# Start-up of the first stage: order of the opening loads, the weight preparation and the first adjacency cast on the sync, scalar and vector engines

A Trainium2 kernel in raw Bass, reviewed for correctness before it was run.

## The reference

~~~python
import numpy as np
import jax
import jax.numpy as jnp
def _softmax(x, axis=-1):
    return jax.nn.softmax(x, axis=axis)
def _gelu(x):
    return jax.nn.gelu(x, approximate=True)
def _silu(x):
    return jax.nn.silu(x)
def _sigmoid(x):
    return jax.nn.sigmoid(x)
def _layernorm(x, axis=-1, eps=1e-05):
    m = jnp.mean(x, axis=axis, keepdims=True)
    v = jnp.var(x, axis=axis, keepdims=True)
    return (x - m) / jnp.sqrt(v + eps)
def _scatter_add(tgt, idx, src, axis=0):
    return tgt.at[idx].add(src)
def _segment_sum(src, seg, n):
    return jax.ops.segment_sum(src, seg, n)
kernel_name = 'mk_adj_ffn_d1_adj_r2_b9e5c7'
def setup_inputs(seed: int=0):
    np.random.seed(seed)
    _w = jnp.asarray
    def _rec_inputs():
        import jax
        import jax.numpy as jnp
        _gk = jax.random.key(seed)
        x = -0.0002928 + 1 * jax.random.normal(jax.random.fold_in(_gk, 1), (2048, 512), jnp.float32)
        _a = jax.random.bernoulli(jax.random.fold_in(_gk, 2), 0.00390625, (2048, 2048))
        _a = jnp.logical_or(_a, jnp.swapaxes(_a, -1, -2))
        _a = jnp.logical_or(_a, jnp.eye(2048, dtype=bool))
        _af = _a.astype(jnp.float32)
        adj = _af
        return (x, adj)
    x, adj = _rec_inputs()
    def _L0_gnn_setup():
        import jax, jax.numpy as jnp
        import numpy as np
        N = 2048
        D_IN = 512
        H = 16
        DH = D_IN // H
        ALPHA = 0.2
        MASK_VAL = -65500.0
        key = jax.random.key(seed)
        ks = jax.random.split(key, 7)
        x = jax.random.normal(ks[0], (N, D_IN), dtype=jnp.float32)
        adj = jax.random.randint(ks[1], (N, N), 0, 2).astype(jnp.float32)
        s = 1.0 / np.sqrt(D_IN)
        W_seq = jax.random.normal(ks[2], (D_IN, D_IN), dtype=jnp.float32) * s
        a1 = jax.random.normal(ks[3], (DH,), dtype=jnp.float32) / np.sqrt(DH)
        a2 = jax.random.normal(ks[4], (DH,), dtype=jnp.float32) / np.sqrt(DH)
        W_out = jax.random.normal(ks[5], (D_IN, D_IN), dtype=jnp.float32) * s
        b_out = jax.random.normal(ks[6], (D_IN,), dtype=jnp.float32) * 0.01
        return {'x': x, 'adj': adj, 'W_seq': W_seq, 'a1': a1, 'a2': a2, 'W_out': W_out, 'b_out': b_out}
    _L0_gnn_all = _L0_gnn_setup()
    _L0_gnn_in = {k: v for k, v in _L0_gnn_all.items() if k in ('W_seq', 'a1', 'a2', 'W_out', 'b_out')}
    del _L0_gnn_all
    def _L0_ffn_setup():
        import jax, jax.numpy as jnp
        import numpy as np
        key = jax.random.key(seed)
        ks = jax.random.split(key, 6)
        B, S, D, F, E = (4, 1024, 512, 2048, 4)
        sd = 1.0 / np.sqrt(D)
        sf = 1.0 / np.sqrt(F)
        return {'x': jax.random.normal(ks[0], (B, S, D), jnp.float32), 'router_w': jax.random.normal(ks[1], (D, E), jnp.float32) * sd, 'w1': jax.random.normal(ks[2], (E, D, F), jnp.float32) * sd, 'b1': jnp.zeros((E, F), jnp.float32), 'w2': jax.random.normal(ks[3], (E, F, D), jnp.float32) * sf, 'b2': jnp.zeros((E, D), jnp.float32)}
    _L0_ffn_all = _L0_ffn_setup()
    _L0_ffn_in = {k: v for k, v in _L0_ffn_all.items() if k in ('router_w', 'w1', 'b1', 'w2', 'b2')}
    del _L0_ffn_all
    return {'x': x, 'adj': adj, 'L0_gnn_W_seq': _L0_gnn_in['W_seq'], 'L0_gnn_a1': _L0_gnn_in['a1'], 'L0_gnn_a2': _L0_gnn_in['a2'], 'L0_gnn_W_out': _L0_gnn_in['W_out'], 'L0_gnn_b_out': _L0_gnn_in['b_out'], 'L0_ffn_router_w': _L0_ffn_in['router_w'], 'L0_ffn_w1': _L0_ffn_in['w1'], 'L0_ffn_b1': _L0_ffn_in['b1'], 'L0_ffn_w2': _L0_ffn_in['w2'], 'L0_ffn_b2': _L0_ffn_in['b2']}
def reference(x, adj, L0_gnn_W_seq, L0_gnn_a1, L0_gnn_a2, L0_gnn_W_out, L0_gnn_b_out, L0_ffn_router_w, L0_ffn_w1, L0_ffn_b1, L0_ffn_w2, L0_ffn_b2):
    import jax
    import jax.numpy as jnp
    def _L0_gnn_ref(x, adj, W_seq, a1, a2, W_out, b_out):
        import jax, jax.numpy as jnp
        import numpy as np
        N = 2048
        D_IN = 512
        H = 16
        DH = D_IN // H
        ALPHA = 0.2
        MASK_VAL = -65500.0
        seq = (x @ W_seq).reshape(N, H, DH)
        score1 = jnp.einsum('nhd,d->hn', seq, a1)
        score2 = jnp.einsum('nhd,d->hn', seq, a2)
        scores = score1[:, :, None] + score2[:, None, :]
        scores = jax.nn.leaky_relu(scores, negative_slope=ALPHA)
        scores = scores + (1.0 - adj)[None, :, :] * MASK_VAL
        attn = jax.nn.softmax(scores, axis=-1)
        hidden = jnp.einsum('hij,jhd->ihd', attn, seq).reshape(N, D_IN)
        hidden = hidden @ W_out + b_out
        return jax.nn.elu(hidden)
    def _L0_ffn_ref(x, router_w, w1, b1, w2, b2):
        import jax, jax.numpy as jnp
        import numpy as np
        B, S, D = x.shape
        E = w1.shape[0]
        denom = jnp.arange(1, S + 1, dtype=x.dtype)[None, :, None]
        ctx = jnp.cumsum(x, axis=1) / denom
        logits = jnp.einsum('bsd,de->bse', ctx, router_w)
        probs = jax.nn.softmax(logits, axis=-1)
        idx = jnp.argmax(probs, axis=-1)
        gate = jnp.take_along_axis(probs, idx[..., None], axis=-1)
        onehot = jax.nn.one_hot(idx, E, dtype=x.dtype)
        y = jnp.zeros_like(x)
        for e in range(E):
            h = jax.nn.gelu(jnp.einsum('bsd,df->bsf', x, w1[e]) + b1[e])
            y_e = jnp.einsum('bsf,fd->bsd', h, w2[e]) + b2[e]
            y = y + onehot[..., e:e + 1] * y_e
        return gate * y
    x = x + _L0_gnn_ref(_layernorm(x, axis=-1), adj, L0_gnn_W_seq, L0_gnn_a1, L0_gnn_a2, L0_gnn_W_out, L0_gnn_b_out)
    x = x + _L0_ffn_ref(_layernorm(x, axis=-1)[None], L0_ffn_router_w, L0_ffn_w1, L0_ffn_b1, L0_ffn_w2, L0_ffn_b2)[0]
    return x
_drawn_inputs = setup_inputs
def setup_inputs(seed=0):
    import zlib
    import numpy as np
    out = dict(_drawn_inputs(seed))
    spreads = {'L0_ffn_b1': (0.0, 0.471), 'L0_ffn_b2': (0.0, 0.313)}
    factors = {}
    for name, (base, spread) in spreads.items():
        noise = np.random.default_rng([zlib.crc32(name.encode()), seed]).standard_normal(out[name].shape)
        drawn = base * np.exp(spread * noise) if base else spread * noise
        out[name] = jnp.asarray(drawn.astype(out[name].dtype))
    for name, factor in factors.items():
        out[name] = (out[name] * factor).astype(out[name].dtype)
    return out
~~~

## The kernel before

This version passed the check below.

Parts that the change does not touch are left out, as marked.

~~~python
import concourse.bass as bass
from concourse import mybir
from contextlib import ExitStack
def gat_moe_kernel(nc, x, adj, w_seq, a1, a2, w_out, b_out, router_w, w1, b1, w2, b2, out):
    fp32, fp16, bf16, i32 = mybir.dt.float32, mybir.dt.float16, mybir.dt.bfloat16, mybir.dt.int32
    ALU = mybir.AluOpType
    ACT = mybir.ActivationFunctionType
    X = mybir.AxisListType.X
    ds = bass.ds
    P = 128
    N, D = x.shape
    DH = a1.shape[0]
    H = D // DH
    NT = N // P
    KC = D // P
    C = DH + 1
    BD = 2 * C
    Q = 3
    ALPHA = 0.2
    EPS = 1e-5
    SCALE = 256.0
    UNSCALE = 1.0 / (SCALE * SCALE)
    STEEP = 2.0 ** 100
    PAIRS = H // 2
    HALF = NT // 2
    SLOTS = 6
    RING = 4
    G_RING = 8
    COMB_BASE = 1
    BD_STEPS = 8
    LOGITS_AT = 5
    EXP_AT = LOGITS_AT + 9
    ONEHOT_AT = EXP_AT + 7
    ROUTE_STEPS = ONEHOT_AT + 18
    FUSED = (5, 13)
    FUSED_LAST = (3, 8, 13)
    MADE = NT - len(FUSED)
    G_BASE = 2 * NT
    E, F = b1.shape
    FC = F // P
    SLOT = 2 * P
    TT = SLOT // P
    SLOTS_MOE = (N + E * (SLOT - 1)) // SLOT
    CH = 2 * KC
    W = D + 2
    HSCALE = 64.0
    ctx = ExitStack()
    with ctx:
# ... lines 49 to 113 left out
        at[0] = bd_region
        x_in = [sb(f"x_in{b}", [P, D], fp32) for b in range(2)]
        adj_in = [sb(f"adj_in{b}", [P, N], fp32) for b in range(2)]
        adj_b = [sb(f"adj_b{b}", [P, N], bf16) for b in range(2)]
        xs = [sb(f"xs{b}", [P, D], fp32) for b in range(2)]
        x_hl = [sb(f"x_hl{b}", [P, 2, D], fp16) for b in range(2)]
# ... lines 120 to 123 left out
        rstd = [sb(f"rstd{b}", [P, 1], fp32) for b in range(2)]
        degree = [sb(f"degree{b}", [P, 1], fp32) for b in range(2)]
        alone = [sb(f"alone{b}", [P, 1], fp32) for b in range(2)]
        wf = sb("wf", [P, KC, D], fp32)
# ... lines 128 to 211 left out
        psum = ctx.enter_context(nc.psum_tensor("psum", [P, 8, 512], fp32))
# ... lines 213 to 215 left out
        sorted_x = nc.dram_tensor("sorted_x", [SLOTS_MOE * SLOT, W], fp32, kind="Internal").ap()
        x1_dram = nc.dram_tensor("x1_dram", [N, D], fp32, kind="Internal").ap()
        s1_dram = nc.dram_tensor("s1_dram", [H, N], fp32, kind="Internal").ap()
        def sem(name):
            return ctx.enter_context(nc.semaphore(name))
        passed = sem("passed")
        consts, consts0 = sem("consts"), sem("consts0")
        x_loaded = [sem(f"x_loaded{b}") for b in range(2)]
        adj_loaded = [sem(f"adj_loaded{b}") for b in range(2)]
        wq_loaded, wo_loaded, a_loaded, bo_loaded = sem("wq_loaded"), sem("wo_loaded"), sem("a_loaded"), sem("bo_loaded")
        wprod_done = sem("wprod_done")
# ... lines 227 to 230 left out
        hi_done, lo_done, xtr_done, xT_done = (sem(n) for n in ("hi_done", "lo_done", "xtr_done", "xT_done"))
        cast_done, alone_done, amax_done, atr_done, adjT_a, adjT_v = (sem(n) for n in ("cast_done", "alone_done", "amax_done", "atr_done", "adjT_a", "adjT_v"))
        proj_done, s_done, vals_done, s_copied = (sem(n) for n in ("proj_done", "s_done", "vals_done", "s_copied"))
        factors, top_mm, factors_act = sem("factors"), sem("top_mm"), sem("factors_act")
# ... lines 235 to 269 left out
        def chain_apart(eng, s, ins, n):
            ins.then_inc(s, 1)
            wait_apart(eng, s, n)
        x_t = x.rearrange("(t p) d -> p t d", p=P)
        adj_t = adj.rearrange("(t p) n -> p t n", p=P)
        x1_t = x1_dram.rearrange("(t p) d -> p t d", p=P)
        sorted_x_t = sorted_x.rearrange("(s p) d -> p s d", p=P)
        def pipeline(eng, first, steady, ebbing, end, body):
            def turn(i, b, k):
                def tile(lag):
                    if isinstance(i, int):
                        t = i + lag
                        return (t, t % 2, t // 2) if 0 <= t < NT else None
                    return i + lag, (b + lag) % 2, k + (b + lag) // 2
                return tile
            for i in range(first, steady):
                body(i, turn(i, i % 2, i // 2))
            with eng.Fori(steady // 2, ebbing // 2) as k:
                for b in range(2):
                    body(None, turn(2 * k + b, b, k))
            for i in range(ebbing, end):
                body(i, turn(i, i % 2, i // 2))
        FIRST_STAGE = (-2, 4, NT - 2, NT + 1)
        LAST_STAGE = (-1, KC + 2, NT - 2, NT + 5)
        def slot_loop(eng, body):
            body(0, 0, 0, True)
            body(1, 1, 0, True)
            with eng.Fori(1, SLOTS_MOE // 2) as k:
                body(2 * k, 0, k, True)
                body(2 * k + 1, 1, k, True)
            assert SLOTS_MOE % 2
            body(SLOTS_MOE - 1, 0, SLOTS_MOE // 2, False)
        def multiply_weights(eng, i):
            return eng.tensor_tensor(wprod[i].rearrange("p c (h d) -> p (c h) d", d=DH), wf[:, :, :].rearrange("p c (h d) -> p (c h) d", d=DH),
                                     aw[:, i:i + 1, :].to_broadcast([P, KC * H, DH]), ALU.mult)
        def make_bd(eng, made, work, h, slot, n):
            v = vals[:, :, ds(h * DH, DH)]
            fb = fac_b[:, :, ds(h, 1)]
            fd = fac_d[:, :, ds(h, 1)]
            dst = bd[:, ds(slot * (NT * Q * BD), NT * Q * BD)].rearrange("p (t q c) -> p t q c", t=NT, q=Q)
            eng.tensor_tensor(work[:, :, 0:DH], v, fb.to_broadcast([P, NT, DH]), ALU.mult).then_inc(made, 1)
            eng.tensor_tensor(work[:, :, C:C + DH], v, fd.to_broadcast([P, NT, DH]), ALU.mult).then_inc(made, 1)
            eng.tensor_copy(work[:, :, DH:C], fb).then_inc(made, 1)
            chain_apart(eng, made, eng.tensor_copy(work[:, :, C + DH:BD], fd), n + 4)
            chain_apart(eng, made, eng.tensor_copy(dst[:, :, 0, :], work[:, :, :]), n + 5)
            chain_apart(eng, made, eng.tensor_tensor(work[:, :, :], work[:, :, :], dst[:, :, 0, :], ALU.subtract), n + 6)
            chain_apart(eng, made, eng.tensor_copy(dst[:, :, 1, :], work[:, :, :]), n + 7)
            chain_apart(eng, made, eng.tensor_tensor(dst[:, :, 2, :], work[:, :, :], dst[:, :, 1, :], ALU.subtract), n + 8)
        block = ctx.enter_context(nc.Block())
        @block.sync
        def _(sp):
            def load_tile(t, b):
                at_least(sp, xs_done, t - 1)
                sp.dma_start(x_in[b][:, :], x_t[:, ds(t, 1), :]).then_inc(x_loaded[b], 16)
                at_least(sp, cast_done, t - 1)
                sp.dma_start(adj_in[b][:, :], adj_t[:, ds(t, 1), :]).then_inc(adj_loaded[b], 16)
            load_tile(0, 0)
            sp.dma_start(wf[:, :, :], w_seq.rearrange("(c p) n -> p c n", p=P)).then_inc(wq_loaded, 16)
            sp.dma_start(aw[:, 0, :], a1.partition_broadcast(P)).then_inc(a_loaded, 16)
            sp.dma_start(aw[:, 1, :], a2.partition_broadcast(P)).then_inc(a_loaded, 16)
            load_tile(1, 1)
            sp.dma_start(rw[:, :, :], router_w.rearrange("(c p) e -> p c e", p=P)).then_inc(rw_loaded, 16)
            with sp.Fori(1, NT // 2) as k:
                t = 2 * k
                load_tile(t, 0)
                load_tile(t + 1, 1)
            sp.wait_ge(s_copied, 3 * NT)
            sp.dma_start(s1_dram, s_row[0:H, :]).then_inc(s1_stored, 16)
            sp.wait_ge(s1_stored, 16)
            def load_row(h, b):
                at_least(sp, step_ready, 2 * MADE * (h - 1))
                if not isinstance(h, int):
                    sp.wait_ge(g_ready, G_BASE + 2 * NT * (h - 1))
                sp.dma_start(s1row[b][:, :], s1_dram[ds(h, 1), :].partition_broadcast(P)).then_inc(s1_loaded[b], 16)
            sp.wait_ge(factors, 9)
            load_row(0, 0)
            load_row(1, 1)
            with sp.Fori(1, H // 2) as k:
                h = 2 * k
                load_row(h, 0)
                load_row(h + 1, 1)
            sp.wait_ge(g_used, G_RING + 4 * NT * (PAIRS - 1))
            sp.dma_start(wo_f[:, :, :], w_out.rearrange("(c p) n -> p c n", p=P)).then_inc(wo_loaded, 16)
            sp.dma_start(bo_bc[:, :], b_out.partition_broadcast(P)).then_inc(bo_loaded, 16)
            sp.wait_ge(comb_done, COMB_BASE + 2 * H)
            def load_chunk(t, e, c):
                g = CH * t + c
                at_least(sp, w_hi_done, g - 1)
                at_least(sp, w_lo_done, g - 1)
                if c < KC:
                    src = w1[ds(e, 1), c * P:(c + 1) * P, :].rearrange("a p f -> p (a f)")
                    dst = stage[g % 2][:, :]
                else:
                    r = (c - KC) * (F // KC)
                    src = w2[ds(e, 1), r:r + F // KC, :].rearrange("a (q p) d -> p (a q) d", p=P)
                    dst = stage[g % 2][:, :].rearrange("p (q d) -> p q d", d=D)
                sp.dma_start(dst, src).then_inc(stage_loaded[g % 2], 16)
            sp.wait_ge(wlo_done, 3)
            sp.wait_ge(cleared, 16)
            for t in range(2):
                sp.dma_start(px[t][:, :], x_t[:, t, :]).then_inc(px_loaded[t], 16)
            for c in range(3):
                load_chunk(0, 0, c)
            for t in range(2, NT):
                sp.wait_ge(x1_done, t - 1)
                sp.dma_start(px[t % 2][:, :], x_t[:, t, :]).then_inc(px_loaded[t % 2], 16)
                if t + 1 < KC + 2:
                    load_chunk(0, 0, t + 1)
                sp.wait_ge(x1_kept, t - 1)
                sp.dma_start(x1_t[:, t - 2, :], x1[:, t - 2, :]).then_inc(x1_stored, 16)
            for t in range(NT - 2, NT):
                sp.wait_ge(x1_kept, t + 1)
                sp.dma_start(x1_t[:, t, :], x1[:, t, :]).then_inc(x1_stored, 16)
            for c in range(KC + 2, CH):
                load_chunk(0, 0, c)
            sp.wait_ge(b1_loaded, 16)
# ... lines 386 to 399 left out
        def _(pool):
# ... lines 401 to 424 left out
            COMB_STEPS = 4
# ... lines 426 to 444 left out
            def pair(p, prepare):
                if prepare:
                    wait_apart(pool, g_used, G_RING + 4 * NT * p)
                for hh in range(2):
                    for half in range(2):
                        if prepare and hh == 0:
                            h = 2 * p + 4 + half
                            make_bd(pool, bd_chain, bdf, h, h % SLOTS, (h - 2) * BD_STEPS)
                        combine(2 * p + hh, half, half, p % 2, hh, 4 * p + 2 * hh + half)
            with pool.Fori(0, PAIRS - 2) as p:
                pair(p, True)
            with pool.Fori(PAIRS - 2, PAIRS) as p:
                pair(p, False)
            pool.wait_ge(comb_done, COMB_BASE + 2 * H)
            def last_stage(i, tile):
                if tile(1):
                    t, b, k = tile(1)
                    if not isinstance(t, int) or t > 1:
                        wait_apart(pool, h_hi_done, t - 1)
                    wait_apart(pool, rden_done, t + 1)
                    pool.tensor_tensor(hn[b][:, :].rearrange("p (h d) -> p h d", d=DH),
                                       vals[:, ds(t, 1), :].rearrange("p a (h d) -> p (a h) d", d=DH),
                                       rden[b][:, :].rearrange("p (h a) -> p h a", a=1).to_broadcast([P, H, DH]), ALU.mult).then_inc(hn_done, 1)
                if tile(-4):
                    t, b, k = tile(-4)
                    wait_apart(pool, x1_done, t + 1)
                    pool.tensor_copy(x1[:, ds(t, 1), :].rearrange("p a d -> p (a d)"), x1_now[b][:, :]).then_inc(x1_kept, 1)
            pipeline(pool, *LAST_STAGE, last_stage)
            pool.wait_ge(cleared, 16)
            pool.wait_ge(route, ROUTE_STEPS)
            for t in range(NT):
                pool.wait_ge(xn_done, t + 1)
                pool.indirect_dma_start(out=sorted_x, out_offset=bass.IndirectOffsetOnAxis(ap=row_of[:, t:t + 1], axis=0),
                                        in_=xn[:, t, :], in_offset=None).then_inc(scattered, 16)
            pool.wait_ge(scattered, 16 * NT)
            pool.wait_ge(x1_stored, 16 * NT)
            def load_slot(t, b):
                if not isinstance(t, int):
                    wait_apart(pool, xg_lo_done, t - 1)
                else:
                    at_least(pool, xg_lo_done, t - 1)
                pool.dma_start(xg[b][:, :, :], sorted_x_t[:, ds(t * TT, TT), :]).then_inc(xg_loaded[b], 16)
            def slot(t, b, k, ahead):
                if ahead:
                    load_slot(t + 1, 1 - b)
                for tt in range(TT):
                    wait_apart(pool, row_done, TT * t + tt + 1)
                    pool.indirect_dma_start(out=out, out_offset=bass.IndirectOffsetOnAxis(ap=to_token[b][:, tt:tt + 1], axis=0),
                                            in_=y_sb[tt][:, :], in_offset=None).then_inc(out_stored[tt], 16)
                    if tt == 0 and ahead:
                        load_x1(t + 1, 1 - b)
            def load_x1(t, b):
                wait_apart(pool, tokens_known, t + 1)
                for tt in range(TT):
                    pool.indirect_dma_start(out=x1g[b][:, tt, :], out_offset=None, in_=x1_dram,
                                            in_offset=bass.IndirectOffsetOnAxis(ap=from_token[b][:, tt:tt + 1], axis=0)).then_inc(x1g_loaded[b], 16)
            load_slot(0, 0)
            load_x1(0, 0)
            slot_loop(pool, slot)
            for tt in range(TT):
                pool.wait_ge(out_stored[tt], 16 * SLOTS_MOE)
        @block.scalar
        def _(act):
            act.wait_ge(consts0, 2)
            def first_stage(i, tile):
                if i == 0:
                    act.wait_ge(wprep, 4)
                    act.activation(wa_hi[:, :, :], wa[:, :, :], ACT.Copy, scale=SCALE).then_inc(whi_done, 1)
                if tile(1):
                    t, b, k = tile(1)
                    act.wait_ge(mv_done, t + 1)
                    act.activation(std[b][:, :], mv[b][:, 1:2], ACT.Sqrt, bias=eps_col[:, :],
                                   scale=1.0 / (SCALE * SCALE)).then_inc(std_done, 1)
                if tile(0):
                    t, b, k = tile(0)
                    act.wait_ge(atr_done, 2 * t + 1)
                    act.activation(adjT[:, 0:NT // 2, ds(t * P, P)],
                                   bank[4].bitcast(bf16).rearrange("p (j c) -> p j c", c=P), ACT.Copy).then_inc(adjT_a, 1)
                if tile(1):
                    t, b, k = tile(1)
                    act.wait_ge(xs_done, t + 1)
                    at_least(act, xtr_done, t - 1)
                    act.activation(x_hl[b][:, 0, :], xs[b][:, :], ACT.Copy).then_inc(hi_done, 1)
                if i == -1:
                    act.wait_ge(wq_loaded, 16)
                    act.activation(wq_hi[:, :, :], wf[:, :, :], ACT.Copy, scale=SCALE).then_inc(whi_done, 1)
                if tile(2):
                    t, b, k = tile(2)
                    act.wait_ge(adj_loaded[b], 16 * (k + 1))
                    at_least(act, atr_done, 2 * (t - 1))
                    at_least(act, alone_done, t - 1)
                    act.activation(adj_b[b][:, :], adj_in[b][:, :], ACT.Copy, accum_out=degree[b][:, :]).then_inc(cast_done, 1)
                if tile(-1):
                    t, b, k = tile(-1)
                    act.wait_ge(proj_done, t + 1)
                    act.activation(vals[:, ds(t, 1), :], bank[2 + b], ACT.Copy, scale=UNSCALE).then_inc(vals_done, 1)
            pipeline(act, *FIRST_STAGE, first_stage)
            act.wait_ge(factors, 8)
            act.activation(fac_b[:, :, :], sy[:, :, :], ACT.Exp).then_inc(factors_act, 1)
            act.activation(fac_d[:, :, :], sy[:, :, :], ACT.Exp, scale=ALPHA).then_inc(factors_act, 1)
            act.activation(fac_a[:, :, :], sa[:, :, :], ACT.Exp).then_inc(factors_act, 1)
            act.activation(fac_c[:, :, :], sc[:, :, :], ACT.Exp).then_inc(factors_act, 1)
            act.wait_ge(factors_act, 4)
            act.wait_ge(factors, 9)
            def pair(p, fused):
                made = 0
                for hh in range(2):
                    h = 2 * p + hh
                    act.activation(bias_now[hh][:, :], steep_bias[:, :, ds(h, 1)].rearrange("p t a -> p (t a)"), ACT.Copy).then_inc(bias_done, 1)
                    act.wait_ge(bias_done, h + 1)
                    act.wait_ge(s1_loaded[hh], 16 * (p + 1))
                    for half in range(2):
                        w = 2 * hh + half
                        for j in range(NT):
                            if j in fused:
                                continue
                            back = [(ww, jj) for ww in range(-1, w + 1) for jj in range(NT)
                                    if jj not in (fused if ww >= 0 else FUSED) and (ww, jj) < (w, j)][-RING]
                            act.wait_ge(g_ready, G_BASE + 4 * NT * p + back[0] * NT + back[1] + 1)
                            ins = act.activation(steps[made % RING][:, :], s1row[hh][:, half * (N // 2):(half + 1) * (N // 2)],
                                                 ACT.Relu, bias=bias_now[hh][:, j:j + 1], scale=STEEP)
                            ins.then_inc(step_ready, 1)
                            made += 1
            with act.Fori(0, PAIRS - 1) as p:
                pair(p, FUSED)
            pair(PAIRS - 1, FUSED_LAST)
            def chunk_hi(t, b, c, k):
                act.wait_ge(stage_loaded[c % 2], 16 * ((CH // 2) * t + c // 2 + 1))
                if c == 0:
                    at_least(act, down_mm, TT * (t - 1))
                dst = wbuf[b][0][:, c, :] if c < KC else wbuf[b][2][:, (c - KC) * KC:(c - KC + 1) * KC, :].rearrange("p q d -> p (q d)")
                act.activation(dst, stage[c % 2][:, :], ACT.Copy, scale=SCALE).then_inc(w_hi_done, 1)
            act.wait_ge(wo_loaded, 16)
            act.activation(wo_hi[:, :, :], wo_f[:, :, :], ACT.Copy, scale=SCALE).then_inc(whi_done, 1)
            def last_stage(i, tile):
                if i is not None and 2 <= i < KC + 2:
                    chunk_hi(0, 0, i - 2, 0)
                if i is not None and NT + 1 <= i < NT + 3:
                    chunk_hi(0, 0, i - (NT + 1) + KC, 0)
                if tile(-4):
                    t, b, k = tile(-4)
                    act.wait_ge(x1tr_done, t + 1)
                    at_least(act, logit_mm, t - 1)
                    act.activation(x1T[b][:, :, :].rearrange("p c q -> p (c q)"), bank[4 + b], ACT.Copy).then_inc(x1T_done, 1)
                if tile(0):
                    t, b, k = tile(0)
                    act.wait_ge(htr_done, t + 1)
                    at_least(act, out_mm, t - 1)
                    act.activation(hT[b][:, :, :, :].rearrange("p a b c -> p (a b c)"), bank[b].bitcast(fp16), ACT.Copy).then_inc(hT_done, 1)
                if tile(-2):
                    t, b, k = tile(-2)
# ... lines 596 to 601 left out
                if tile(1):
                    t, b, k = tile(1)
                    act.wait_ge(hn_done, t + 1)
                    at_least(act, htr_done, t - 1)
                    act.activation(h_hl[b][:, 0, :], hn[b][:, :], ACT.Copy, scale=SCALE).then_inc(h_hi_done, 1)
            pipeline(act, *LAST_STAGE, last_stage)
            act.wait_ge(mv2_done, NT)
            act.activation(std2[:, :].rearrange("p (t a) -> p t a", a=1), mv2[:, :, 1:2], ACT.Sqrt, bias=eps1[:, :]).then_inc(route_act, 1)
            act.wait_ge(route, EXP_AT)
            act.activation(expd[:, :, :], ctx_l[:, :, :], ACT.Exp).then_inc(route_act, 1)
            for c in range(KC + 2, CH):
                chunk_hi(0, 0, c, 0)
            def tokens_hi(t, b, k):
                act.wait_ge(xg_loaded[b], 16 * (k + 1))
                at_least(act, xgtr_done, TT * t)
                act.activation(xg_hl[:, :, 0, :], xg[b][:, :, 0:D], ACT.Copy, scale=SCALE).then_inc(xg_hi_done, 1)
            def tokens_T(t, b):
                act.wait_ge(xgtr_done, TT * t + 1)
                at_least(act, up_mm, FC * (t - 1))
                act.activation(xgT[b][:, :, :, 0:P].rearrange("p a c q -> p (a c) q"), bank[6].bitcast(fp16).rearrange("p (a q) -> p a q", q=P), ACT.Copy).then_inc(xgT_a, 1)
            def slot(t, b, k, ahead):
                act.wait_ge(bias_loaded[b], 32 * (k + 1))
                for f in range(FC):
                    act.wait_ge(up_mm, FC * t + f + 1)
                    at_least(act, hid_lo, FC * t + f - 3)
                    act.activation(hid[f % 4][:, :], bank[f % 4][:, 0:SLOT], ACT.Gelu_apprx_tanh, bias=b1_now[b][:, f:f + 1], scale=UNSCALE).then_inc(gelu_done, 1)
                    if ahead and f % 4 == 3:
                        chunk_hi(t + 1, 1 - b, f // 4, k)
                if ahead:
                    tokens_hi(t + 1, 1 - b, k + b)
                    for c in range(KC, CH - 1):
                        chunk_hi(t + 1, 1 - b, c, k)
                    tokens_T(t + 1, 1 - b)
                    chunk_hi(t + 1, 1 - b, CH - 1, k)
            tokens_hi(0, 0, 0)
            tokens_T(0, 0)
            slot_loop(act, slot)
        @block.vector
        def _(dve):
            dve.sem_inc(g_ready, G_BASE)
            def weights():
                dve.wait_ge(wq_loaded, 16)
                dve.wait_ge(a_loaded, 32)
                multiply_weights(dve, 0).then_inc(wprep, 1)
                for i in range(2):
                    if i == 0:
                        dve.wait_ge(wprep, 1)
                    else:
                        dve.wait_ge(wprod_done, 1)
                    dve.tensor_reduce(wa[:, :, i * H:(i + 1) * H], wprod[i].rearrange("p c (h d) -> p c h d", d=DH), X, ALU.add).then_inc(wprep, 1)
                dve.wait_ge(consts, 9)
                dve.reciprocal(per_token[:, :], token_no[:, :]).then_inc(wprep, 1)
                dve.wait_ge(whi_done, 1)
                dve.scalar_tensor_tensor(wq_lo[:, :, :].rearrange("p c n -> p (c n)"), wf[:, :, :].rearrange("p c n -> p (c n)"), SCALE, wq_hi[:, :, :].rearrange("p c n -> p (c n)"), ALU.mult, ALU.subtract).then_inc(wlo_done, 1)
            def weights_low():
                dve.wait_ge(whi_done, 2)
                dve.scalar_tensor_tensor(wa_lo[:, :, :], wa[:, :, :], SCALE, wa_hi[:, :, :], ALU.mult, ALU.subtract).then_inc(wlo_done, 1)
            def first_stage(i, tile):
                if i == 0:
                    weights()
                if i == 1:
                    weights_low()
                if tile(1):
                    t, b, k = tile(1)
                    dve.wait_ge(x_loaded[b], 16 * (k + 1))
                    dve.bn_stats(stats[b][:, :], x_in[b][:, :]).then_inc(stats_done, 1)
                    at_least(dve, std_done, t - 1)
                    wait_apart(dve, stats_done, t + 1)
                    dve.bn_aggr(mv[b][:, :], stats[b][:, :]).then_inc(mv_done, 1)
                if tile(0):
                    t, b, k = tile(0)
                    dve.wait_ge(xtr_done, t + 1)
                    at_least(dve, s_done, t - 1)
                    dve.tensor_copy(xT[b][:, :, :, :].rearrange("p a b c -> p (a b c)"), bank[b].bitcast(fp16)).then_inc(xT_done, 1)
                if tile(1):
                    t, b, k = tile(1)
                    dve.wait_ge(std_done, t + 1)
                    dve.reciprocal(rstd[b][:, :], std[b][:, :]).then_inc(rstd_done, 1)
                    dve.wait_ge(rstd_done, t + 1)
                    at_least(dve, hi_done, t - 1)
                    dve.tensor_scalar(xs[b][:, :], x_in[b][:, :], mv[b][:, 0:1], rstd[b][:, :], ALU.subtract, ALU.mult).then_inc(xs_done, 1)
                    dve.wait_ge(cast_done, t + 1)
                    dve.tensor_scalar(alone[b][:, :], degree[b][:, :], 0.5, None, ALU.is_lt).then_inc(alone_done, 1)
                    dve.wait_ge(alone_done, t + 1)
                    dve.tensor_scalar(adj_b[b][:, :], adj_b[b][:, :], alone[b][:, :], None, ALU.max).then_inc(amax_done, 1)
                if tile(1):
                    t, b, k = tile(1)
                    dve.wait_ge(hi_done, t + 1)
                    dve.tensor_tensor(x_hl[b][:, 1, :], xs[b][:, :], x_hl[b][:, 0, :], ALU.subtract).then_inc(lo_done, 1)
                if tile(0):
                    t, b, k = tile(0)
                    dve.wait_ge(atr_done, 2 * t + 2)
                    dve.tensor_copy(adjT[:, NT // 2:NT, ds(t * P, P)], bank[5].bitcast(bf16).rearrange("p (j c) -> p j c", c=P)).then_inc(adjT_v, 1)
                if tile(-1):
                    t, b, k = tile(-1)
                    dve.wait_ge(s_done, t + 1)
                    dve.tensor_scalar(s_tok[:, ds(t, 1), :], bank[6 + b][:, 0:2 * H], UNSCALE, None, ALU.mult).then_inc(s_copied, 1)
                    dve.tensor_scalar(s_row[:, ds(t * P, P)], bank[6 + b][0:2 * H, P:2 * P], UNSCALE, None, ALU.mult).then_inc(s_copied, 1)
                    dve.reduce_max(top_tile[:, ds(t, 1)], bank[6 + b][0:2 * H, P:2 * P], X).then_inc(s_copied, 1)
            pipeline(dve, *FIRST_STAGE, first_stage)
            dve.wait_ge(s_copied, 3 * NT)
            chain(dve, factors, dve.reduce_max(top_row[:, :], top_tile[:, :], X), 1)
            chain(dve, factors, dve.tensor_scalar(top_diag[:, :], identf[0:2 * H, 0:2 * H], top_row[:, :], UNSCALE, ALU.mult, ALU.mult), 2)
            dve.wait_ge(top_mm, 1)
            chain(dve, factors, dve.tensor_copy(top[:, :], bank[0][:, 0:2 * H]), 3)
            top2 = top[:, H:2 * H].rearrange("p (a h) -> p a h", a=1).to_broadcast([P, NT, H])
            chain(dve, factors, dve.tensor_tensor(sx[:, :, :], s_tok[:, :, 0:H], top2, ALU.add), 4)
            dve.tensor_scalar(sa[:, :, :], sx[:, :, :], 1.0 - ALPHA, 0.0, ALU.mult, ALU.min).then_inc(factors, 1)
            dve.tensor_scalar(sc[:, :, :], sx[:, :, :], ALPHA - 1.0, 0.0, ALU.mult, ALU.min).then_inc(factors, 1)
            dve.tensor_tensor(sy[:, :, :], s_tok[:, :, H:2 * H], top2, ALU.subtract).then_inc(factors, 1)
            dve.tensor_scalar(steep_bias[:, :, :], s_tok[:, :, H:2 * H], STEEP, None, ALU.mult).then_inc(factors, 1)
            dve.tensor_scalar(neg_s2[:, :, :], s_tok[:, :, H:2 * H], -1.0, None, ALU.mult).then_inc(factors, 1)
            dve.wait_ge(factors_act, 2)
            dve.wait_ge(vals_done, NT)
            for h in range(2):
                make_bd(dve, bd_first, bdf_first, h, h, h * BD_STEPS)
            def copy_tails(pair, r):
                dst = tsum[:, ds((pair % 2) * (NT * 2 * C), NT * 2 * C)].rearrange("p (t g c) -> p t g c", t=NT, g=2)
                for g in range(2):
                    src = tails[r % 2][:, :, g * Q * C:(g + 1) * Q * C].rearrange("p t (q c) -> p t c q", q=Q)
                    ins = dve.tensor_reduce(dst[:, 4 * r:4 * r + 4, g, :], src, X, ALU.add)
                ins.then_inc(t_free, 1)
            for r in range(4):
                dve.wait_ge(t_done, r + 1)
                copy_tails(0, r)
            def pair(p, ahead, fused):
                made = 0
                for hh in range(2):
                    h = 2 * p + hh
                    dve.wait_ge(s1_loaded[hh], 16 * (p + 1))
                    for half in range(2):
                        w = 4 * p + 2 * hh + half
                        q0 = half * (N // 2)
                        for j in range(NT):
                            dve.wait_ge(g_used, NT * w + j + 1)
                            mask = adjT[:, j, q0:q0 + N // 2]
                            if j in fused:
# ... lines 739 to 744 left out
                            ins.then_inc(g_ready, 1)
                            if j == 5 and ahead:
                                dve.wait_ge(t_done, w + 5)
                                dve.wait_ge(comb_done, COMB_BASE + 4 * p)
# ... lines 749 to 764 left out
            def last_stage(i, tile):
# ... lines 766 to 780 left out
                if tile(-3):
# ... lines 782 to 790 left out
                    dve.bn_stats(stats2[:, ds(t, 1), :].rearrange("p a d -> p (a d)"), x1_now[b][:, :]).then_inc(bn2_done, 1)
                if i is not None and 2 <= i < KC + 2:
                    chunk_lo(0, 0, i - 2)
            dve.wait_ge(whi_done, 3)
# ... lines 795 to 899 left out
            def slot(t, b, k, ahead):
                for f in range(FC):
# ... lines 902 to 907 left out
                    dve.scalar_tensor_tensor(hidT[:, 1, f, :], hid[f % 4][:, :], HSCALE, hidT[:, 0, f, :], ALU.mult, ALU.subtract).then_inc(hid_lo, 1)
                    if ahead and f % 4 == 3:
                        chunk_lo(t + 1, 1 - b, f // 4)
                if ahead:
# ... lines 912 to 923 left out
        def _(pe):
# ... lines 925 to 927 left out
            def first_stage(i, tile):
                if tile(0):
# ... lines 930 to 937 left out
                    for half, copied in enumerate((adjT_a, adjT_v)):
                        at_least(pe, copied, t)
                        dst = bank[4 + half].bitcast(bf16)
                        for n in range(NT // 2):
                            j = half * (NT // 2) + n
                            ins = pe.transpose(dst[:, n * P:(n + 1) * P], adj_b[b][:, j * P:(j + 1) * P], identb[:, :])
                        ins.then_inc(atr_done, 1)
                if tile(-1):
                    t, b, k = tile(-1)
# ... lines 947 to 962 left out
            def all_neighbours(pair, r):
                src = bd[:, ds((pair % 3) * (2 * NT * Q * BD), 2 * NT * Q * BD)].rearrange("p (g t q c) -> p t g q c", g=2, t=NT, q=Q)
                for i in range(4):
                    it = 4 * r + i
                    for j in range(NT):
                        ins = pe.matmul(tails[r % 2][:, i, 0:2 * Q * C], adjT[:, j, it * P:(it + 1) * P], src[:, j, :, :, C:BD],
                                        start=(j == 0 and i % 2 == 0), stop=(j == NT - 1), skip_group_check=True)
                ins.then_inc(t_done, 1)
            pe.wait_ge(bd_first, 2 * BD_STEPS)
# ... lines 972 to 978 left out
            def pair(p, ahead):
                if ahead:
                    pe.wait_ge(bd_chain, BD_STEPS * (2 * p + 2))
                for hh in range(2):
                    src = bd[:, ds((p % 3) * (2 * NT * Q * BD) + hh * (NT * Q * BD), NT * Q * BD)].rearrange("p (t c) -> p t c", t=NT)
                    for half in range(2):
# ... lines 985 to 989 left out
                        for j in range(NT):
                            pe.wait_ge(g_ready, G_BASE + NT * w + j + 1)
                            for i in range(HALF):
                                ins = pe.matmul(sums[:, i, 0:Q * BD], gmask[j % G_RING][:, i * P:(i + 1) * P], src[:, j, :],
                                                start=(j == 0 and i % 2 == 0), stop=(j == NT - 1), skip_group_check=True)
                            ins.then_inc(g_used, 1)
            pair(0, True)
# ... lines 997 to 1047 left out
            def slot(t, b, k, ahead):
# ... lines 1049 to 1059 left out
                for tt in range(TT):
                    if tt == 1 and ahead:
                        token_transposes(t + 1)
                    at_least(pe, y_done, TT * t + tt - 1)
                    for f in range(FC):
                        if tt == 0:
                            pe.wait_ge(hid_lo, FC * t + f + 1)
                        for i, (s, w) in enumerate(((0, w2_hi), (0, w2_lo), (1, w2_hi))):
                            ins = pe.matmul(bank[4 + tt], hidT[:, s, f, tt * P:(tt + 1) * P], w[:, f, :], start=(f == 0 and i == 0), stop=(f == FC - 1 and i == 2))
                    ins.then_inc(down_mm, 1)
            token_transposes(0)
            slot_loop(pe, slot)
_INS = ['x', 'adj', 'L0_gnn_W_seq', 'L0_gnn_a1', 'L0_gnn_a2', 'L0_gnn_W_out', 'L0_gnn_b_out', 'L0_ffn_router_w',
        'L0_ffn_w1', 'L0_ffn_b1', 'L0_ffn_w2', 'L0_ffn_b2']
_OUTS = [((2048 + 256, 512), 'float32')]
def kernel(**inputs):
# ... lines 1076 to 1081 left out
    for name in _INS:
        a = _np.ascontiguousarray(inputs[name])
        arrays[f"in_{name}_dram"] = a
        args.append(nc.dram_tensor(f"in_{name}_dram", a.shape, _mybir.dt.from_np(a.dtype), kind="ExternalInput").ap())
    for i, (shape, dtype) in enumerate(_OUTS):
        dt = _mybir.dt.from_np(_np.dtype(dtype))
        args.append(nc.dram_tensor(f"out_{i}_dram", shape, dt, kind="ExternalOutput").ap())
# ... lines 1089 to 1092 left out
~~~

## The change

The change shortens the lead-in of the attention layer's first stage. The sync queue opens with the small first tile of `x` and goes straight on to `w_seq`, `a1`, `a2` and the router weights, so the 1 MiB adjacency tiles no longer stand in front of them. The vector engine prepares the weight products right after it normalises tile 0, and the scalar engine splits `wf` into its high part before its first adjacency cast. The cast body becomes the helper `cast_adj`, so that tile 0 can be cast at turn -1 and every later tile in its usual place.

~~~diff
--- before.py
+++ after.py
@@ -322,13 +322,12 @@
                 at_least(sp, xs_done, t - 1)
                 sp.dma_start(x_in[b][:, :], x_t[:, ds(t, 1), :]).then_inc(x_loaded[b], 16)
                 at_least(sp, cast_done, t - 1)
                 sp.dma_start(adj_in[b][:, :], adj_t[:, ds(t, 1), :]).then_inc(adj_loaded[b], 16)
-            load_tile(0, 0)
+            sp.dma_start(x_in[0][:, :], x_t[:, 0, :]).then_inc(x_loaded[0], 16)
             sp.dma_start(wf[:, :, :], w_seq.rearrange("(c p) n -> p c n", p=P)).then_inc(wq_loaded, 16)
             sp.dma_start(aw[:, 0, :], a1.partition_broadcast(P)).then_inc(a_loaded, 16)
             sp.dma_start(aw[:, 1, :], a2.partition_broadcast(P)).then_inc(a_loaded, 16)
-            load_tile(1, 1)
             sp.dma_start(rw[:, :, :], router_w.rearrange("(c p) e -> p c e", p=P)).then_inc(rw_loaded, 16)
             with sp.Fori(1, NT // 2) as k:
                 t = 2 * k
                 load_tile(t, 0)
@@ -505,8 +504,13 @@
                 pool.wait_ge(out_stored[tt], 16 * SLOTS_MOE)
         @block.scalar
         def _(act):
             act.wait_ge(consts0, 2)
+            def cast_adj(t, b, k):
+                act.wait_ge(adj_loaded[b], 16 * (k + 1))
+                at_least(act, atr_done, 2 * (t - 1))
+                at_least(act, alone_done, t - 1)
+                act.activation(adj_b[b][:, :], adj_in[b][:, :], ACT.Copy, accum_out=degree[b][:, :]).then_inc(cast_done, 1)
             def first_stage(i, tile):
                 if i == 0:
                     act.wait_ge(wprep, 4)
                     act.activation(wa_hi[:, :, :], wa[:, :, :], ACT.Copy, scale=SCALE).then_inc(whi_done, 1)
@@ -527,14 +531,11 @@
                     act.activation(x_hl[b][:, 0, :], xs[b][:, :], ACT.Copy).then_inc(hi_done, 1)
                 if i == -1:
                     act.wait_ge(wq_loaded, 16)
                     act.activation(wq_hi[:, :, :], wf[:, :, :], ACT.Copy, scale=SCALE).then_inc(whi_done, 1)
-                if tile(2):
-                    t, b, k = tile(2)
-                    act.wait_ge(adj_loaded[b], 16 * (k + 1))
-                    at_least(act, atr_done, 2 * (t - 1))
-                    at_least(act, alone_done, t - 1)
-                    act.activation(adj_b[b][:, :], adj_in[b][:, :], ACT.Copy, accum_out=degree[b][:, :]).then_inc(cast_done, 1)
+                    cast_adj(0, 0, 0)
+                if tile(2) and i != -2:
+                    cast_adj(*tile(2))
                 if tile(-1):
                     t, b, k = tile(-1)
                     act.wait_ge(proj_done, t + 1)
                     act.activation(vals[:, ds(t, 1), :], bank[2 + b], ACT.Copy, scale=UNSCALE).then_inc(vals_done, 1)
@@ -656,10 +657,8 @@
             def weights_low():
                 dve.wait_ge(whi_done, 2)
                 dve.scalar_tensor_tensor(wa_lo[:, :, :], wa[:, :, :], SCALE, wa_hi[:, :, :], ALU.mult, ALU.subtract).then_inc(wlo_done, 1)
             def first_stage(i, tile):
-                if i == 0:
-                    weights()
                 if i == 1:
                     weights_low()
                 if tile(1):
                     t, b, k = tile(1)
@@ -679,8 +678,10 @@
                     dve.reciprocal(rstd[b][:, :], std[b][:, :]).then_inc(rstd_done, 1)
                     dve.wait_ge(rstd_done, t + 1)
                     at_least(dve, hi_done, t - 1)
                     dve.tensor_scalar(xs[b][:, :], x_in[b][:, :], mv[b][:, 0:1], rstd[b][:, :], ALU.subtract, ALU.mult).then_inc(xs_done, 1)
+                    if i == -1:
+                        weights()
                     dve.wait_ge(cast_done, t + 1)
                     dve.tensor_scalar(alone[b][:, :], degree[b][:, :], 0.5, None, ALU.is_lt).then_inc(alone_done, 1)
                     dve.wait_ge(alone_done, t + 1)
                     dve.tensor_scalar(adj_b[b][:, :], adj_b[b][:, :], alone[b][:, :], None, ALU.max).then_inc(amax_done, 1)
~~~

## The check

The check is the build for the chip, then a run in the instruction-level simulator with its race detector on. The run must end, and the outputs must be finite and agree with the reference within bounds. The ways it can end:

A. it passes
B. a data race: two accesses to the same memory (SBUF, PSUM or DRAM) that nothing orders, a PSUM bank conflict among them
C. a semaphore race: a wait that different increments can meet, or an increment or clear that is not ordered with a wait and can change what the wait sees
D. deadlock or hang: instructions wait on each other for ever, whether the build finds the cycle, the simulator stops, or the run times out
E. NaN or inf turns up in an output or on the way
F. wrong values: finite, but they differ from the reference by more than the check allows
G. a read of memory that was never written or still holds another tile's data, or an access out of bounds
H. the build refuses the kernel: no space, an operand or instruction that the hardware rules do not allow, or a check of the builder such as low-precision accumulation
I. the chip stops the program with an error

## The review, before the run

**Opening loads (least trusted).** Before, `load_tile(0, 0)` and `load_tile(1, 1)` filled `x_in[0]`, `adj_in[0]`, `x_in[1]` and `adj_in[1]`. After, only `sp.dma_start(x_in[0][:, :], x_t[:, 0, :])` remains ahead of the loop. The loop is `sp.Fori(1, NT // 2)`, so its first call is `load_tile(2, 0)`.

No added line loads adjacency tile 0, `x` tile 1 or adjacency tile 1. The pool block is only partly shown, but the hunk offsets (335 to 334 after the first hunk, 505 to 504 at the second) leave no edit there. A load of those tiles already in the pool block would have raced with `load_tile` and doubled the counts in the passing version.

**Counts on `adj_loaded[0]`.**
- The first reader is `cast_adj(0, 0, 0)` on the scalar engine at turn -1, with `act.wait_ge(adj_loaded[b], 16 * (k + 1))`, so it needs 16.
- The first increment now comes from `load_tile(2, 0)`. That load stands behind `at_least(sp, cast_done, t - 1)`, which is `cast_done >= 1`.
- The first increment of `cast_done` comes from `cast_adj(0, 0, 0)` itself.

This is a closed cycle: the scalar engine waits for the sync engine's load, and the sync engine waits for the scalar engine's cast.

**How far each engine gets.**
- Sync issues `x` tile 0, `wf`, both `aw` rows and `rw`. It passes `xs_done >= 1`, issues `x` tile 2 into `x_in[0]`, then stops at `cast_done >= 1`.
- Scalar skips tile 0's cast at turn -2. At turn -1 it does `std`, the high half of `x_hl` and `wq_hi`, then stops with `adj_loaded[0]` at 0.
- Vector normalises tile 0 and runs `weights()`, then stops at `dve.wait_ge(cast_done, t + 1)`.
- PE cannot transpose adjacency tile 0 without the cast, so later work starves.

Even without this cycle, `x_loaded[1]` and `adj_loaded[1]` would stay one load short. Their first increment would be tile 3, which would then be taken for tile 1.

**Moved `weights()`.** It needs `wq_loaded` 16, `a_loaded` 32, `consts` 9, the other engine's `wprod_done`, and `whi_done >= 1`. The scalar engine gives that last one with `wq_hi`, which comes before its blocked cast in program order. `wq_hi` needs `xs_done >= 1` ahead of it, and the vector engine issues that before `weights()`. No cycle arises here. The order of increments on `wprep`, `whi_done` and `wlo_done` is unchanged, and `act.wait_ge(wprep, 4)` at turn 0 still matches four increments.

**Helper and shapes.** `if tile(2) and i != -2` drops exactly tile 0. Inside the `Fori`, `i` is `None`, so the test holds. Turn -1 casts tile 0 and then tile 1, so the order of `cast_done` is kept. The new `x` load has the same two-dimensional form as the `px` loads. The build has no evident reason to refuse it.

**Reuse of `x_in[0]`.** Tile 2 lands only after `xs_done >= 1`, which follows both reads of tile 0, so there is no race. `adj_in` and `adj_b` are not read, because the wait in front of the cast never passes. Uninitialised data therefore does not reach an instruction.

**PSUM and numerics.** The diff changes no bank, accumulation flag or formula. The program does not get as far as the attention sums.

The Trainium skill's page on debugging hangs lists an unsatisfiable set of semaphore waits as the first cause of a kernel hang, and this is that pattern. The remaining doubt is a race reported in the short prefix that does run. That prefix differs from the passing version mainly in the earlier `weights()`, whose buffers are guarded by the same semaphores.

Chances: A 3%, B 2%, C 1%, D 91%, E 0.5%, F 0.5%, G 1%, H 0.5%, I 0.5%.

Forecast: D

## The result

The version deadlocked.

~~~text
DeadlockException: Deadlock detected!
simulate(): machine quiescent with 52 timeline(s) still parked — deadlock:
  core 0 I-1081: parked on SemWait { wait: SyncWait { sync_type: semaphore, id: 136, ant_name: Some("factors_act"), wait_mode: sem_ge_imm, wait_value: Some(4), wait_reg: None }, receive_overhead_ns: 8 }
  core 0 I-11294: parked on SemWait { wait: SyncWait { sync_type: semaphore, id: 124, ant_name: Some("cast_done"), wait_mode: sem_ge_reg, wait_value: None, wait_reg: Some("SP_tmp_238") }, receive_overhead_ns: 0 }
  core 0 I-1986: parked on DeviceAcquire { device: Engine { engine: Activation, component: WAIT_STAGE }, role: OTHER, parts: DeviceParts { mask: 65535, mode: 0 } }
  core 0 I-1986: parked on SemWait { wait: SyncWait { sync_type: semaphore, id: 105, ant_name: Some("adj_loaded0"), wait_mode: sem_ge_imm, wait_value: Some(16), wait_reg: None }, receive_overhead_ns: 8 }
  core 0 I-1988: parked on DeviceAcquire { device: Engine { engine: Activation, component: WAIT_STAGE }, role: OTHER, parts: DeviceParts { mask: 65535, mode: 0 } }
  core 0 I-1990: parked on DeviceAcquire { device: Engine { engine: Activation, component: WAIT_STAGE }, role: OTHER, parts: DeviceParts { mask: 65535, mode: 0 } }
  core 0 I-1992: parked on DeviceAcquire { device: Engine { engine: Activation, component: WAIT_STAGE }, role: OTHER, parts: DeviceParts { mask: 65535, mode: 0 } }
  core 0 I-1994: parked on DeviceAcquire { device: Engine { engine: Activation, component: WAIT_STAGE }, role: OTHER, parts: DeviceParts { mask: 65535, mode: 0 } }
  core 0 I-1996: parked on DeviceAcquire { device: Engine { engine: Activation, component: WAIT_STAGE }, role: OTHER, parts: DeviceParts { mask: 65535, mode: 0 } }
  core 0 I-1999: parked on DeviceAcquire { device: Engine { engine: Activation, component: WAIT_STAGE }, role: OTHER, parts: DeviceParts { mask: 65535, mode: 0 } }
  core 0 I-3205: parked on SemWait { wait: SyncWait { sync_type: semaphore, id: 124, ant_name: Some("cast_done"), wait_mode: sem_ge_imm, wait_value: Some(1), wait_reg: None }, receive_overhead_ns: 7 }
  core 0 I-3207: parked on DeviceAcquire { device: Engine { engine: DVE, component: WAIT_STAGE }, role: OTHER, parts: DeviceParts { mask: 65535, mode: 0 } }
  core 0 I-3209: parked on DeviceAcquire { device: Engine { engine: DVE, component: WAIT_STAGE }, role: OTHER, parts: DeviceParts { mask: 65535, mode: 0 } }
  core 0 I-3211: parked on DeviceAcquire { device: Engine { engine: DVE, component: WAIT_STAGE }, role: OTHER, parts: DeviceParts { mask: 65535, mode: 0 } }
[cut]
~~~

## The repair

A later version passed the same check. Against the failing version:

~~~diff
--- before.py
+++ after.py
@@ -321,18 +321,20 @@
             def load_tile(t, b):
                 at_least(sp, xs_done, t - 1)
                 sp.dma_start(x_in[b][:, :], x_t[:, ds(t, 1), :]).then_inc(x_loaded[b], 16)
                 at_least(sp, cast_done, t - 1)
                 sp.dma_start(adj_in[b][:, :], adj_t[:, ds(t, 1), :]).then_inc(adj_loaded[b], 16)
             sp.dma_start(x_in[0][:, :], x_t[:, 0, :]).then_inc(x_loaded[0], 16)
             sp.dma_start(wf[:, :, :], w_seq.rearrange("(c p) n -> p c n", p=P)).then_inc(wq_loaded, 16)
             sp.dma_start(aw[:, 0, :], a1.partition_broadcast(P)).then_inc(a_loaded, 16)
             sp.dma_start(aw[:, 1, :], a2.partition_broadcast(P)).then_inc(a_loaded, 16)
+            sp.dma_start(adj_in[0][:, :], adj_t[:, 0, :]).then_inc(adj_loaded[0], 16)
+            load_tile(1, 1)
             sp.dma_start(rw[:, :, :], router_w.rearrange("(c p) e -> p c e", p=P)).then_inc(rw_loaded, 16)
             with sp.Fori(1, NT // 2) as k:
                 t = 2 * k
                 load_tile(t, 0)
                 load_tile(t + 1, 1)
             sp.wait_ge(s_copied, 3 * NT)
             sp.dma_start(s1_dram, s_row[0:H, :]).then_inc(s1_stored, 16)
             sp.wait_ge(s1_stored, 16)
             def load_row(h, b):
~~~

## Why

**The fault.** The change took `load_tile(0, 0)` and `load_tile(1, 1)` out of the sync queue's opening. It put back only `sp.dma_start(x_in[0][:, :], x_t[:, 0, :]).then_inc(x_loaded[0], 16)`. The loop `with sp.Fori(1, NT // 2) as k` begins at tile 2, so nothing loads adjacency tile 0, `x` tile 1 or adjacency tile 1. Over the whole stage `x` would get 15 loads and the adjacency 14, where 16 tiles of each are to be read.

**Order of events.**
- Sync: after the opening loads it enters `load_tile(2, 0)`. It passes `at_least(sp, xs_done, t - 1)`, a wait for 1, and issues the `x` load. It then stops at `at_least(sp, cast_done, t - 1)`, which asks for 1. The adjacency load that would first increment `adj_loaded[0]` is the next line.
- Scalar: at turn -1 it reaches `cast_adj(0, 0, 0)`, whose `act.wait_ge(adj_loaded[b], 16 * (k + 1))` asks for 16. The first increment of `cast_done` is on the activation at the end of that same call.
- Vector: after `xs_done` and `weights()` for tile 0 it stops at `dve.wait_ge(cast_done, t + 1)`, a wait for 1.

Sync and scalar each hold what the other waits for, and vector waits behind scalar. The tool shows the same three waits: `I-1986` on `adj_loaded0` with value 16, `I-11294` on `cast_done` through the register `SP_tmp_238`, and `I-3205` on `cast_done` with value 1. Apart from a second entry of `I-1986` itself, the Activation and DVE entries on `WAIT_STAGE` fit instructions queued behind these waits.

**The repair.** `sp.dma_start(adj_in[0][:, :], adj_t[:, 0, :]).then_inc(adj_loaded[0], 16)` stands before the loop with no wait on `cast_done`. It gives the scalar engine its 16 and breaks this cycle.

`load_tile(1, 1)` is needed as well. By the code, without it (not run) vector at turn 0 would wait for `x_loaded[1]` at 16. The first load into `x_in[1]` would be in `load_tile(3, 1)`, behind `xs_done >= 2`, and the second `xs_done` comes from tile 1 itself. For tile 1 the `t - 1` thresholds are 0, so its loads wait for nothing.

This is a cure. Each of the four load semaphores again gets eight increments of 16, matching the last wait of 128 for each parity, and the tiles arrive in the order in which they are read.

The helper `cast_adj`, the cast of tile 0 moved to turn -1 and the earlier `weights()` all stay in the passing version. They do not cause the deadlock.

**Not settled.** The message is cut. It does not name the engine of `I-1081`, parked on `factors_act` at 4. The increments of that semaphore in the printed code come after the first stage, so the entry is a consequence. The speed gained by the reordering is not shown.

## On a chip

A chip would hang too, since the cycle lies in the program's own waits and does not depend on the checker. This rests on the code and on the Trainium skill's page on debugging hangs, which names an unsatisfiable set of semaphore waits as a cause of hangs; it was not run on a chip.

## The review in hindsight

The review was right, and the three stopping places it gave for sync, scalar and vector match the tool's waits. The deciding step was "The first increment now comes from `load_tile(2, 0)`", followed by the observation that this load stands behind a `cast_done` that only the blocked cast can raise. It had first used the hunk offsets to exclude a replacement load in the pool block.

One side remark is wrong. "Their first increment would be tile 3, which would then be taken for tile 1" assumes that `load_tile(3, 1)` could issue its loads. That call first waits for `xs_done >= 2`, and the second `xs_done` needs `x_loaded[1]` at 16, so tile 3 would never be loaded. The missing `load_tile(1, 1)` would close a second cycle, not deliver the wrong tile. The `at_least(sp, xs_done, t - 1)` line shows it.

## What to carry to other kernels

When opening loads are reordered or split, list every tile loaded before the steady loop and check that the list still covers every trip the loop's start index skips. Count the increments of each load semaphore against its largest wait. For the first load left inside the loop, look at the buffer-reuse wait in front of it: if the consumer that satisfies it waits for a count that only loads behind that wait can raise, the engines deadlock. Do this for each buffer parity, since restoring one missing load may leave another cycle.
